# A change to a kernel

A Trainium2 kernel in raw Bass. Each change is traced through the code before it is run; then its result is given, and at the end why.

## The inputs

From the reference program:

~~~python
kernel_name = 'mk_gnn_ffn_d1_gnn_r32_4f9da9'
~~~

The reference program's inputs, by name, type and shape:

~~~text
x: float32 [3125, 256]
src: int32 [53125]
dst: int32 [53125]
L0_gnn_W_self: float32 [256, 256]
L0_gnn_W_neigh: float32 [256, 256]
L0_gnn_b: float32 [256]
L0_ffn_gate_w: float32 [256, 16]
L0_ffn_gate_b: float32 [16]
L0_ffn_w1: float32 [16, 256, 512]
L0_ffn_b1: float32 [16, 512]
L0_ffn_w2: float32 [16, 512, 256]
L0_ffn_b2: float32 [16, 256]
L0_ffn_gamma: float32 [256]
L0_ffn_beta: float32 [256]
~~~

## The kernel

This version passes the check below. Parts that the changes do not touch are left out, as marked.

~~~python
import concourse.bass as bass
from concourse import mybir
from contextlib import ExitStack
N = 3125
D = 256
E = 53125
NEXP = 16
F = 512
EPS = 1e-5
P = 128
KC = D // P
FC = F // P
BT = 125
NB = N // BT
GB = 5
NG = NB // GB
GT = GB * BT
ET = -(-E // P)
TPR = 8
ER = ET // TPR
# ... lines 21 to 24 left out
NIT = ET // RING
LAG = 2
AGGW = N + P + 9
FAR = 1.0e6
NWIN = -(-N // P)
# ... lines 30 to 38 stand in the diff
NTHR = -(-N // P)
def build(nc, x, src, dst, w_self, w_neigh, gnn_b, gate_w, gate_b, w1, b1, w2, b2, gamma, beta, out):
    f32, f16, i32, u32 = mybir.dt.float32, mybir.dt.float16, mybir.dt.int32, mybir.dt.uint32
    ALU = mybir.AluOpType
    ACT = mybir.ActivationFunctionType
    AX = mybir.AxisListType
    ctx = ExitStack()
    with ctx:
        def sb(name, shape, dt=f32):
            return ctx.enter_context(nc.sbuf_tensor(name, shape, dt))
        def sem(name):
            return ctx.enter_context(nc.semaphore(name))
        def dram(name, shape, dt=f32):
            return nc.dram_tensor(name, shape, dt, kind="Internal").ap()
# ... lines 53 to 59 stand in the diff
        AGG = sb("AGG", [P, KC + 1, AGGW])
        ident = sb("ident", [P, P])
        ident16 = sb("ident16", [P, P], f16)
        iota = sb("iota", [P, P])
        iotap = sb("iotap", [P, 1])
        iota16 = sb("iota16", [P, P], f16)
        ones16 = sb("ones16", [P, P], f16)
        bias_one = sb("bias_one", [1, BT])
# ... lines 68 to 71 left out
        gw = sb("gw", [P, KC, NEXP])
        brow = sb("brow", [1, D])
        gb_b = sb("gb_b", [BT, NEXP])
        beta_b = sb("beta_b", [BT, D])
        b1T = sb("b1T", [P, NEXP * FC])
        need = sb("need", [1, ER + 1])
        lg = sb("lg", [BT, NEXP])
        m8 = sb("m8", [BT, 8])
# ... lines 80 to 88 stand in the diff
            a = at[0]
            at[0] += words
            assert at[0] <= ARENA, at[0]
            return arena[:, a:a + words]
        pro = W2[:, :, :, :, :].rearrange("p e s c f -> p (e s c f)").bitcast(f32)
        X = pro[0:BT, 0:NB * D].rearrange("p (b d) -> p b d", d=D)
# ... lines 95 to 130 left out
        hx_x = part(D)
        hT = part(2 * KC * BT // 2).bitcast(f16).rearrange("p (a k t) -> p a k t", a=2, k=KC)
        deg = part(BT)
        meanT = part(KC * BT).rearrange("p (k t) -> p k t", t=BT)
        xx = part(2 * D).rearrange("p (a d) -> p a d", d=D)
        xh = part(D).bitcast(f16).rearrange("p (a d) -> p a d", d=D)
        xtT = part(KC * BT).rearrange("p (k t) -> p k t", t=BT)
        stats = part(6)[0:BT, :]
# ... lines 139 to 147 stand in the diff
        AFTER_GT = N + 1
        ag = [AFTER_GT]
        def spare(words):
            a = ag[0]
            ag[0] += words
            assert ag[0] <= (KC + 1) * AGGW, ag[0]
            return agg_f[:, a:a + words]
        wt = spare(NB * 2)[0:BT, :].rearrange("p (b k) -> p b k", k=2)
        dl = spare(NB)[0:BT, :]
        e1 = spare(NB)[0:BT, :]
        oh2 = spare(NB * 2 * NEXP)[0:BT, :].rearrange("p (b k e) -> p b k e", k=2, e=NEXP)
# ... lines 159 to 175 stand in the diff
        hr = part(2 * F).rearrange("p (s t) -> p s t", t=F)
        hh = part(2 * F // 2).bitcast(f16).rearrange("p (s t) -> p s t", t=F)
        hl = part(2 * F // 2).bitcast(f16).rearrange("p (s t) -> p s t", t=F)
        yo = part(4 * D).rearrange("p (s d) -> p s d", d=D)
        WPLACE = 2 * KC * F + 4 * FC * D
        agg_w = agg_f[:, AFTER_GT:AFTER_GT + WPLACE].bitcast(f16)
# ... lines 182 to 188 stand in the diff
        w2_f = W2[:, :, :, :, :].rearrange("p e s c f -> p (e s c f)").bitcast(f32)
        late = [f[:, s * GB * 2 * D:(s + 1) * GB * 2 * D] for f in (w1_f, w2_f) for s in range(6)]
        XX3 += late[0:NG - 1]
        XX3 = [z.rearrange("p (b a d) -> p b a d", a=2, d=D) for z in XX3]
        late = late[NG - 1:]
        Z = [z.rearrange("p (b k d) -> p b k d", k=2, d=D) for z in late[0:NG]]
        late = late[NG:]
        Y = [late[c // 2][:, c % 2 * GB * D:(c % 2 + 1) * GB * D].rearrange("p (b d) -> p b d", d=D) for c in range(NG)]
# ... lines 197 to 202 left out
        rstd3 = [part(GB)[0:BT, :] for _ in range(2)]
        nmr3 = [part(GB)[0:BT, :] for _ in range(2)]
        tmp3 = [part(GB)[0:BT, :] for _ in range(2)]
        PS = ctx.enter_context(nc.psum_tensor("PS", [P, 8, 512], f32))
        p_agg = [PS[:, b * (KC + 1):(b + 1) * (KC + 1), 0:P] for b in range(2)]
        p_hT = PS[:, 6, 0:KC * P].bitcast(f16).rearrange("p (a k t) -> p a k t", a=2, k=KC)
        p_xT = PS[:, 6, KC * P:2 * KC * P].rearrange("p (k t) -> p k t", t=P)
        p_x1 = PS[0:BT, 7, 0:D]
# ... lines 211 to 218 stand in the diff
        p_sum = [PS[0:BT, 3 * s:3 * s + 3, :].rearrange("p n (h d) -> p (n h) d", d=D) for s in range(2)]
        const_loaded = sem("const_loaded")
        consts_made = sem("consts_made")
        edges_loaded = sem("edges_loaded")
        edge_pads = sem("edge_pads")
        x_loaded = [sem(f"x_loaded{c}") for c in range(NG)]
# ... lines 225 to 245 left out
        adds_done = sem("adds_done")
# ... lines 247 to 250 left out
        w2_hi = sem("w2_hi")
        w2_lo = sem("w2_lo")
# ... lines 253 to 265 left out
        xx_stored = sem("xx_stored")
        xh_stored = sem("xh_stored")
        xtT_made = sem("xtT_made")
        xtT_copied = sem("xtT_copied")
        logits = sem("logits")
        logits_out = sem("logits_out")
# ... lines 272 to 283 stand in the diff
        ohs_made = sem("ohs_made")
        pos_made = sem("pos_made")
        counted = sem("counted")
# ... lines 287 to 293 stand in the diff
        meta_taken = sem("meta_taken")
        w1_copied = sem("w1_copied")
        w2_copied = sem("w2_copied")
        l1_done = sem("l1_done")
# ... lines 298 to 303 left out
        zx_loaded = [sem(f"zx_loaded{q}") for q in range(NG)]
# ... lines 305 to 317 left out
        DMA = 16
        def carry(engine):
            engine.sem_inc(waits_passed, 1)
        def counted_link(engine, signal, base):
            n = [0]
            def link(ins, alone=False):
                n[0] += 1
                ins.then_inc(signal, 1)
                engine.wait_ge(signal, base + n[0])
                if alone:
                    carry(engine)
# ... lines 329 to 337 left out
        def run_item(job, n, ahead, m):
            k = n + ahead
            if m is not None:
                job(k % 4, m + k // 4)
            elif 0 <= k < NITEM:
                job(k % 4, k // 4)
        block = ctx.enter_context(nc.Block())
        SPANS = [(0, LAG, "both", None), (LAG, LAG + 1, "both", "first"), (LAG + 1, NEXP - 1, "both", "block"),
# ... lines 346 to 353 stand in the diff
            rest = E - full * L
            sp.wait_ge(edge_pads, 3)
            for t, a in ((srow, src), (drow, dst), (drow2, dst)):
                sp.dma_start(t[0:full, :], a[0:full * L].rearrange("(r c) -> r c", c=L)).then_inc(edges_loaded, DMA)
                sp.dma_start(t[full:ER, 0:rest], a[full * L:E].rearrange("(r c) -> r c", r=1)).then_inc(edges_loaded, DMA)
            for c in range(NG):
                sp.dma_start(X[:, c * GB:(c + 1) * GB, :], x_b[c]).then_inc(x_loaded[c], DMA)
# ... lines 361 to 368 left out
            for c in range(NG):
# ... lines 370 to 373 left out
                sp.dma_start(h_b[c], H16[:, c * GB:(c + 1) * GB, :, :].rearrange("p b a d -> p b (a d)")).then_inc(h_stored, DMA)
            sp.wait_ge(h_stored, NG * DMA)
            sp.wait_ge(edge_out, 6)
            sp.sem_inc(w1_lo, 1)
            sp.sem_inc(w2_lo, 1)
            sp.sem_inc(hT_made, 1)
            sp.sem_inc(x1_made, 1)
            sp.sem_inc(xx_stored, DMA)
            sp.sem_inc(xh_stored, DMA)
            def block_load(j):
                sp.wait_ge(hT_made, j + 1)
                sp.dma_start(hx_h[0:BT, :, :], h_tab[bass.ds(j * BT, BT), :].rearrange("p (a d) -> p a d", a=2)).then_inc(hxh_loaded, DMA)
                sp.wait_ge(x1_made, j + 1)
                sp.dma_start(hx_x[0:BT, :], x[bass.ds(j * BT, BT), :]).then_inc(hxx_loaded, DMA)
            def block_store(j):
                sp.wait_ge(x1_ready, j + 1)
                sp.dma_start(xx_tab[bass.ds(j * BT, BT), :].rearrange("p (a d) -> p a d", a=2), xx[0:BT, :, :]).then_inc(xx_stored, DMA)
                sp.wait_ge(xt_lo, j + 1)
                carry(sp)
                sp.dma_start(xh_tab[bass.ds(j * BT, BT), :].rearrange("p (a d) -> p a d", a=2), xh[0:BT, :, :]).then_inc(xh_stored, DMA)
            for lo, hi, weights, own in SPANS:
                with sp.Fori(lo, hi) as i:
                    if weights == "both":
                        sp.wait_ge(w1_lo, i + 1)
                        sp.dma_start(wstg1.rearrange("p (k f) -> p k f", f=F),
                                     w1[bass.ds(i, 1), :, :].rearrange("e (k p) f -> p (e k) f", p=P)).then_inc(w1_loaded, DMA)
                        sp.wait_ge(w2_lo, i + 1)
                        sp.dma_start(wstg2.rearrange("p (c d) -> p c d", d=D),
                                     w2[bass.ds(i, 1), :, :].rearrange("e (c p) d -> p (e c) d", p=P)).then_inc(w2_loaded, DMA)
                    if weights == "last w1":
                        sp.wait_ge(w2_lo, NEXP)
                        sp.dma_start(wstg2.rearrange("p (k f) -> p k f", f=F),
                                     w1[NEXP - 1, :, :].rearrange("(k p) f -> p k f", p=P)).then_inc(w1_loaded, DMA)
                    if own:
                        block_load(i - LAG)
                    if own in ("block", "last"):
# ... lines 410 to 443 stand in the diff
            sp.wait_ge(w2_copied, NITEM)
            xx_load(1)
            for s in range(4):
                sp.wait_ge(yo_out[s], NITEM // 4 * DMA)
            for q in range(NG):
                if q >= 2:
                    xx_load(q)
                sp.dma_start(Z[q][0:BT, :, :, :],
                             z_tab[2 * q * GT:2 * (q + 1) * GT, :].rearrange("(b p k) d -> p b k d", p=BT, k=2)).then_inc(zx_loaded[q], DMA)
# ... lines 453 to 455 left out
            sp.wait_ge(out_stored, NG * DMA)
        @block.gpsimd
        def _(pool):
            g = nc.gpsimd
            g.iota(iota[:, :], [[1, P]], base=0, channel_multiplier=0, allow_small_or_imprecise_dtypes=True).then_inc(consts_made, 1)
            g.iota(iotap[:, :], [[0, 1]], base=0, channel_multiplier=1, allow_small_or_imprecise_dtypes=True).then_inc(consts_made, 1)
            g.iota(need[0:1, 1:ER + 1], [[BT, NIT], [0, 2]], base=-BT * (LAG - 1), channel_multiplier=0,
                   allow_small_or_imprecise_dtypes=True).then_inc(consts_made, 1)
            g.memset(ident[:, :], 0.0).then_inc(consts_made, 1)
            g.memset(lower[:, :], 0.0).then_inc(consts_made, 1)
            g.memset(bias_one[:, :], WSS).then_inc(consts_made, 1)
            g.memset(ones16[:, :], 1.0).then_inc(consts_made, 1)
# ... lines 468 to 470 left out
            g.affine_select(out=ident[:, :], in_=ident[:, :], compare_op=ALU.not_equal, fill=1.0,
                            base=0, pattern=[[-1, P]], channel_multiplier=1).then_inc(consts_made, 1)
            g.affine_select(out=lower[:, :], in_=lower[:, :], compare_op=ALU.is_ge, fill=1.0,
                            base=0, pattern=[[-1, BT]], channel_multiplier=1).then_inc(consts_made, 1)
            g.tensor_copy(iota16[:, :], iota[:, :]).then_inc(consts_made, 1)
            pool.wait_ge(consts_made, 11)
            g.tensor_copy(ident16[:, :], ident[:, :]).then_inc(consts_made, 1)
# ... lines 478 to 481 left out
            for c in range(POOL_LOW):
                bs = slice(c * GB, (c + 1) * GB)
                pool.wait_ge(h_hi, c + 1)
                g.tensor_tensor(H16[:, bs, 1, :], H[:, bs, :], H16[:, bs, 0, :], ALU.subtract).then_inc(h_lo, 1)
            pool.wait_ge(h_stored, NG * DMA)
            pool.wait_ge(flag_ready, 1)
            flag = pool.value_load(irregular[0:1, 0:1], min_val=0, max_val=1)
            with pool.If(flag == 1):
                with pool.Fori(0, NWIN) as w:
                    with pool.Fori(0, ER) as r:
                        pool.wait_ge(fb_staged, ER * w + r + 1)
                        carry(pool)
                        for j in range(TPR):
                            g.indirect_dma_start(msg[:, j // QT, j % QT, :, :].rearrange("p a d -> p (a d)"), None, h_tab[:, :],
                                                 bass.IndirectOffsetOnAxis(ap=stage[:, j // QT, j % QT:j % QT + 1], axis=0)
                                                 ).then_inc(fb_gathered[j], DMA)
            with pool.Fori(0, NIT) as i:
                for s in range(QR):
                    pool.wait_ge(stage_ready, QR * i + s + 1)
                    carry(pool)
                    for u in range(QT):
                        g.indirect_dma_start(msg[:, s, u, :, :].rearrange("p a d -> p (a d)"), None, h_tab[:, :],
# ... lines 504 to 536 stand in the diff
                    pool_step(s, m)
            for n in range(NITEM - 4, NITEM):
                pool_step(n)
            def add_x1(q):
                pool.wait_ge(scaled, q + 1)
                g.tensor_tensor(Y[q][0:BT, :, :], Y[q][0:BT, :, :], XX3[q][0:BT, :, 0, :], ALU.add).then_inc(out_ready, 1)
            def add_z(q):
                pool.wait_ge(zx_loaded[q], 2 * DMA)
                for bs in BANKED:
                    g.tensor_tensor(Z[q][0:BT, bs, 0, :], Z[q][0:BT, bs, 0, :], Z[q][0:BT, bs, 1, :], ALU.add).then_inc(z_added, 1)
# ... lines 547 to 553 left out
        def _(act):
            a = nc.scalar
            act.wait_ge(edge_T, 1)
            a.activation(srcT[:, 0:ET].rearrange("p (r j) -> p j r", j=TPR), PS[:, 0:TPR, 0:ER], ACT.Copy).then_inc(edge_out, 1)
            a.activation(relT[:, 0:ET].rearrange("p (r j) -> p j r", j=TPR), PS[:, 0:TPR, P:P + ER], ACT.Copy).then_inc(edge_out, 1)
            a.activation(base_row[0:1, :], PS[0:1, 0, 2 * P:2 * P + ER], ACT.Copy).then_inc(edge_out, 1)
            a.activation(b1T[:, :], PS[:, 2, 2 * P:2 * P + NEXP * FC], ACT.Copy).then_inc(edge_out, 1)
# ... lines 561 to 565 left out
            act.wait_ge(h_stored, NG * DMA)
# ... lines 567 to 575 left out
            def stage_quad(i, s):
                act.wait_ge(quads_done, QR * i + s + 1)
                a.activation(stage[:, s, :], srcT[:, bass.ds(RING * i + QT * s, QT)], ACT.Copy).then_inc(stage_ready, 1)
# ... lines 579 to 581 left out
            def xt_high(j):
                act.wait_ge(xt_made, j + 1)
                act.wait_ge(xh_stored, DMA * (j + 1))
# ... lines 585 to 588 left out
            for lo, hi, weights, first, second in LATE:
                with act.Fori(lo, hi) as i:
# ... lines 591 to 598 left out
                    if weights == "both":
                        act.wait_ge(w1_loaded, DMA * i)
                        a.activation(W1[:, bass.ds(i - 1, 1), 0, :, :].rearrange("p e k f -> p (e k f)"), wstg1, ACT.Copy, scale=WS1).then_inc(w1_hi, 1)
# ... lines 602 to 607 left out
                    if weights == "both":
                        act.wait_ge(w2_loaded, DMA * i)
                        a.activation(W2[:, bass.ds(i - 1, 1), 0, :, :].rearrange("p e c d -> p (e c d)"), wstg2, ACT.Copy, scale=WS2).then_inc(w2_hi, 1)
# ... lines 611 to 622 left out
            a.activation(W2[:, NEXP - 1, 0, :, :].rearrange("p c d -> p (c d)"), wstg3, ACT.Copy, scale=WS2).then_inc(w2_hi, 1)
            act.wait_ge(gT_made, 1)
            a.activation(gT, p_gT[:, 0:NB, 0:BT], ACT.Copy).then_inc(gT_copied, 1)
            def x_out(s, m):
# ... lines 627 to 629 left out
                a.activation(xT[:, s % 2, :, :, :], p_x16[s % 2], ACT.Copy).then_inc(x16_copied, 1)
# ... lines 631 to 640 left out
                n = 4 * m + s
                act.wait_ge(relu_done, n + 3)
                act.wait_ge(l2_done, n + 1)
                a.activation(hh[:, s % 2, :], hr[:, s % 2, :], ACT.Copy).then_inc(hi_split, 1)
# ... lines 645 to 651 stand in the diff
            act.wait_ge(items_ready, 1)
            act.sem_inc(relu_done, 2)
            act.sem_inc(yo_ready, 2)
            act.sem_inc(x16_copied, 4)
            def act_step(n, m=None):
                for job, ahead in ((x_out, 3), (relu, 2), (high, 2), (weigh, 0)):
                    run_item(job, n, ahead, m)
# ... lines 659 to 672 left out
        def _(pe):
# ... lines 674 to 685 left out
            pe.sem_inc(quads_done, QR)
# ... lines 687 to 731 left out
            for lo, hi, weights, own in SPANS:
                with pe.Fori(lo, hi) as i:
                    for s in range(QR):
                        if s % 2 == 0:
                            pe.wait_ge(adds_done, 2 * i + s // 2 + 1)
# ... lines 737 to 752 left out
            gate(NB - 2)
            turn_xt(NB - 1)
            gate(NB - 1)
            pe.wait_ge(ohs_made, 1)
# ... lines 757 to 775 stand in the diff
                ins.then_inc(x16_made, 1)
            def up(s, m):
                n = 4 * m + s
                pe.wait_ge(w1_copied, n + 1)
                pe.wait_ge(x16_copied, n + 5)
                pe.wait_ge(relu_done, n + 1)
                for c in range(FC):
                    terms = [(wa, xa, k) for wa, xa in ((0, 0), (0, 1), (1, 0)) for k in range(KC)]
# ... lines 784 to 797 left out
            pe.wait_ge(items_ready, 1)
            pe.wait_ge(gT_copied, 1)
            pe.sem_inc(l1_done, 2)
            pe.sem_inc(l2_done, 2)
# ... lines 802 to 812 left out
            pe.wait_ge(yo_ready, NITEM + 2)
# ... lines 814 to 826 left out
        def _(dve):
# ... lines 828 to 837 left out
            v.tensor_scalar(drowf, drowf, bmin, None, ALU.subtract).then_inc(rows_ready, 1)
            link(v.tensor_scalar(bmax, bmax, bmin, None, ALU.subtract))
            v.tensor_scalar(bad, bmax, float(P) - 0.5, None, ALU.is_gt).then_inc(rows_ready, 1)
# ... lines 841 to 855 left out
            for c in range(POOL_LOW, NG):
# ... lines 857 to 859 left out
                v.tensor_tensor(H16[:, bs, 1, :], H[:, bs, :], H16[:, bs, 0, :], ALU.subtract).then_inc(h_lo_dve, 1)
            dve.wait_ge(const_loaded, 7 * DMA)
            v.tensor_scalar(wn[:, :, :], wnf, WSS, None, ALU.mult).then_inc(edge_out, 1)
            link(v.tensor_scalar(ws[:, 0, :, :], wsf, WSS, None, ALU.mult))
            v.scalar_tensor_tensor(ws[:, 1, :, :], wsf, WSS, ws[:, 0, :, :], ALU.mult, ALU.subtract).then_inc(edge_out, 1)
# ... lines 865 to 873 left out
            def onehots(r, h, signal):
                v.tensor_tensor(oh[:, h, :, :], iota16[:, :].unsqueeze(1).to_broadcast([P, QT, P]),
                                relT[:, bass.ds(TPR * r + QT * h, QT)].unsqueeze(2).to_broadcast([P, QT, P]),
                                ALU.is_equal).then_inc(signal, 1)
            flag = dve.value_load(irregular[0:1, 0:1], min_val=0, max_val=1)
            with dve.If(flag == 1):
                dve.sem_inc(fb_done, 1)
                dve.sem_inc(fb_moved, 1)
                with dve.Fori(0, NWIN) as w:
                    with dve.Fori(0, ER) as r:
                        dve.wait_ge(fb_moved, 2 * w + 1)
                        base = dve.value_load(base_row[0:1, bass.ds(r, 1)], min_val=0, max_val=N)
# ... lines 886 to 891 left out
                        v.tensor_tensor(win, win, p_agg[0], ALU.add).then_inc(fb_done, 1)
                    dve.wait_ge(fb_done, ER * w + ER + 1)
                    v.tensor_scalar(relT[:, 0:ET], relT[:, 0:ET], -float(P), None, ALU.add).then_inc(fb_moved, 1)
                    v.tensor_scalar(base_row[0:1, :], base_row[0:1, :], float(P), float(N), ALU.add, ALU.min).then_inc(fb_moved, 1)
# ... lines 896 to 898 left out
            def quad_onehots(r, h, ahead):
                if ahead is not None:
                    dve.wait_ge(quads_done, ahead + 1 + QR)
                onehots(r, h, oh_ready)
            def add(i, g):
                r = 2 * i + g
                base = dve.value_load(base_row[0:1, bass.ds(r, 1)], min_val=0, max_val=N)
                dve.wait_ge(quads_done, 2 * r + 2 + QR)
                dve.wait_ge(adds_done, r + 2)
                win = AGG[:, :, bass.ds(base, P)]
                v.tensor_tensor(win, win, p_agg[g], ALU.add).then_inc(adds_done, 1)
            dve.sem_inc(adds_done, 2)
            quad_onehots(0, 0, None)
            quad_onehots(0, 1, None)
            def mean(j):
                link, _ = counted_link(dve, deg_step, 2 * j)
                link(v.tensor_scalar_max(deg, AGG[:, KC, bass.ds(j * BT, BT)], 1.0), alone=True)
                link(v.reciprocal(deg, deg))
                v.tensor_tensor(meanT, AGG[:, 0:KC, bass.ds(j * BT, BT)], deg.unsqueeze(1).to_broadcast([P, KC, BT]),
                                ALU.mult).then_inc(mean_made, 1)
            LN_STEPS = 15
            def x1_norm(j):
# ... lines 921 to 924 left out
                dve.wait_ge(xx_stored, DMA * (j + 1))
                v.scalar_tensor_tensor(x1, p_x1, 1.0 / WSS, hx_x[0:BT, :], ALU.mult, ALU.add).then_inc(x1_made, 1)
# ... lines 927 to 931 left out
                v.tensor_scalar(xt, x1, mv[:, 0:1], rstd, ALU.subtract, ALU.mult).then_inc(xt_made, 1)
                dve.wait_ge(xt_made, j + 1)
                v.tensor_tensor(x1, x1, beta_b[:, :], ALU.add).then_inc(x1_ready, 1)
                dve.sem_inc(ln_step, LN_STEPS - n[0])
            def xt_low(j):
                dve.wait_ge(xt_hi, j + 1)
                v.tensor_tensor(xh[0:BT, 1, :], xx[0:BT, 1, :], xh[0:BT, 0, :], ALU.subtract).then_inc(xt_lo, 1)
            def gate_out(j):
                dve.wait_ge(logits, j + 1)
                v.tensor_tensor(lg[:, :], p_lg, gb_b[:, :], ALU.add).then_inc(logits_out, 1)
                dve.wait_ge(logits_out, j + 1)
# ... lines 943 to 948 left out
                v.tensor_copy(val[:, bass.ds(j, 1), :].rearrange("p b k -> p (b k)"), m8[:, 0:2]).then_inc(top_out, 1)
                dve.wait_ge(top_step, 2 * j + 2)
                v.tensor_copy(idxf[:, bass.ds(j, 1), :].rearrange("p b k -> p (b k)"), i8[:, 0:2]).then_inc(top_out, 1)
            dve.sem_inc(top_out, 2)
            for lo, hi, weights, own in SPANS:
                with dve.Fori(lo, hi) as i:
# ... lines 955 to 957 left out
                    if own:
                        dve.wait_ge(adds_done, 2 * i + 3)
# ... lines 960 to 964 left out
                    if weights == "both":
                        dve.wait_ge(w1_hi, i + 1)
                        w = W1[:, bass.ds(i, 1), :, :, :].rearrange("p e a k f -> p (e a) (k f)")
                        v.scalar_tensor_tensor(w[:, 1, :], wstg1, WS1, w[:, 0, :], ALU.mult, ALU.subtract).then_inc(w1_lo, 1)
                    if weights == "last w1":
                        dve.wait_ge(w1_hi, NEXP)
                        w = W1[:, NEXP - 1, :, :, :].rearrange("p a k f -> p a (k f)")
                        v.scalar_tensor_tensor(w[:, 1, :], wstg2, WS1, w[:, 0, :], ALU.mult, ALU.subtract).then_inc(w1_lo, 1)
# ... lines 973 to 979 left out
                    if weights == "both":
                        dve.wait_ge(w2_hi, i + 1)
                        w = W2[:, bass.ds(i, 1), :, :, :].rearrange("p e a c d -> p (e a) (c d)")
                        v.scalar_tensor_tensor(w[:, 1, :], wstg2, WS2, w[:, 0, :], ALU.mult, ALU.subtract).then_inc(w2_lo, 1)
                    if own and own != "last":
                        x1_norm(i - LAG)
            dve.wait_ge(adds_done, ER + 2)
            mean(NB - 1)
            xt_low(NB - 2)
            gate_out(NB - 2)
# ... lines 990 to 1000 stand in the diff
            dve.wait_ge(top_out, 2 * NB + 2)
            v.tensor_tensor(dl, val[:, :, 1], val[:, :, 0], ALU.subtract).then_inc(delta, 1)
            link(v.tensor_tensor(oh2, iota[0:BT, 0:NEXP].unsqueeze(1).unsqueeze(1).to_broadcast([BT, NB, 2, NEXP]),
                                 idxf[:, :, :].unsqueeze(3).to_broadcast([BT, NB, 2, NEXP]), ALU.is_equal))
            link(v.tensor_tensor(by_expert(ohs), oh2[:, :, 0, :].rearrange("p b e -> p e b"),
                                 oh2[:, :, 1, :].rearrange("p b e -> p e b"), ALU.add))
            link(v.tensor_tensor_scan(incl, keep, ohs, 0.0, ALU.mult, ALU.add))
            v.tensor_tensor(excl, incl, ohs, ALU.subtract).then_inc(ohs_made, 1)
            dve.wait_ge(expd, 1)
# ... lines 1010 to 1066 stand in the diff
                v.tensor_copy(w1e[:, s % 2, :, :, :].rearrange("p a k f -> p (a k f)"),
                              W1[:, bass.ds(e, 1), :, :, :].rearrange("p e a k f -> p (e a k f)")).then_inc(w1_copied, 1)
                if not (isinstance(m, int) and m == 0):
                    dve.wait_ge(l2_done, 4 * (m - 1) + s + 3)
                v.tensor_copy(w2e[:, s, :, :, :].rearrange("p a c d -> p (a c d)"),
                              W2[:, bass.ds(e, 1), :, :, :].rearrange("p e a c d -> p (e a c d)")).then_inc(w2_copied, 1)
            def split(s, m):
# ... lines 1074 to 1083 stand in the diff
                for job, ahead in ((load_w, 3), (split, 2)):
                    run_item(job, n, ahead, m)
            for n in range(-3, 4):
                dve_step_of(n)
            with dve.Fori(1, NITEM // 4 - 1) as m:
# ... lines 1089 to 1093 left out
            link, _ = counted_link(dve, dve_step, base2)
            for q in range(NG + 1):
                if q < NG:
# ... lines 1097 to 1105 left out
                    v.scalar_tensor_tensor(nmr3[s], mv3[s][:, :, 0], -1.0, rstd3[s], ALU.mult, ALU.mult).then_inc(stats_made, 1)
                if q >= 1:
                    y = Y[q - 1][0:BT, :, :]
                    dve.wait_ge(normed, q)
                    v.tensor_tensor(y, y, gamma_b[:, :].unsqueeze(1).to_broadcast([BT, GB, D]), ALU.mult).then_inc(scaled, 1)
# ... lines 1111 to 1127 left out
~~~

## The check

Each version is built for the chip and then run in the instruction-level simulator with its race detector on. The run must end, and the outputs must be finite and agree with the reference within bounds. A version can fail by a data race, a semaphore race, a deadlock, NaN or inf, wrong values, a read of memory that it has not written, or a refusal by the build. The simulator fills memory that was never written with NaN and refuses most reads of bytes that still belong to an earlier tile.

## Change 1, to the kernel above

~~~diff
--- before.py
+++ after.py
@@ -30,9 +30,6 @@
 WSS = 16.0
 WS1 = 16.0
 WS2 = 64.0
-REG = 26 * P
-DUMMY = NEXP * REG
-ROW = D + 2
 NITEM = NEXP + (2 * N - NEXP) // P
 SKIP = 1 << 20
 ARENA = 7680
@@ -53,7 +50,6 @@
         h_tab = dram("h_tab", [N, 2 * D], f16)
         xh_tab = dram("xh_tab", [N, 2 * D], f16)
         xx_tab = dram("xx_tab", [N, 2 * D])
-        xs = dram("xs", [DUMMY + P, ROW])
         z_tab = dram("z_tab", [2 * N, D])
         W1 = sb("W1", [P, NEXP, 2, KC, F], f16)
         W2 = sb("W2", [P, NEXP, 2, FC, D], f16)
@@ -80,9 +76,10 @@
         i8 = sb("i8", [BT, 8], u32)
         val = sb("val", [BT, NB, 2])
         idxf = sb("idxf", [BT, NB, 2])
-        items = sb("items", [1, 2, NITEM], i32)
+        items = sb("items", [1, NITEM + 4], i32)
+        tok_of = sb("tok_of", [P, NITEM + 4], i32)
+        meta_of = sb("meta_of", [P, NITEM + 4, 2])
         irregular = sb("irregular", [1, 1], i32)
-        padrow = sb("padrow", [1, NEXP], i32)
         arena = sb("arena", [P, ARENA])
         at = [0]
         def part(words):
@@ -139,9 +136,10 @@
         mv = part(2)[0:BT, :]
         rstd, *tmp = [stats[:, c:c + 1] for c in range(3)]
         at[0] = 0
-        pay_w = part(NB * ROW)
-        pay = pay_w.rearrange("p (b w) -> p b w", w=ROW)
-        pay_i = pay_w.bitcast(i32).rearrange("p (b w) -> p b w", w=ROW)
+        BK = NB * 2
+        CH = BK // NG
+        oh_row = part(BK * P)[0:BT, :].rearrange("p (j c) -> p j c", c=P)
+        part(50)
         wstg3 = part(KC * F)
         agg_f = AGG[:, :, :].rearrange("p k c -> p (k c)")
         gT = agg_f[0:NEXP, 0:N].rearrange("p (b t) -> p b t", t=BT)
@@ -159,17 +157,21 @@
         prod = spare(NB * 2 * NEXP)[0:BT, :].rearrange("p (b k e) -> p b k e", k=2, e=NEXP)
         gates = spare(NB * NEXP)[0:BT, :].rearrange("p (b e) -> p b e", e=NEXP)
         ohs, incl, excl, keep = [spare(NEXP * NB // 2)[0:BT, :].bitcast(f16) for _ in range(4)]
-        posb = spare(NEXP * NB)[0:BT, :]
+        posb_w = spare(NEXP * NB)
+        posb = posb_w[0:BT, :]
         tokf = spare(NB * 2)[0:BT, :].rearrange("p (b k) -> p b k", k=2)
-        slotf = spare(NB * 2)[0:BT, :].rearrange("p (b k) -> p b k", k=2)
-        sloti = spare(NB * 2)[0:BT, :].bitcast(i32).rearrange("p (b k) -> p b k", k=2)
-        padt = spare(ROW)
-        ebase = spare(NEXP)[0:BT, :]
+        slotf = spare(BK)[0:BT, :]
+        rowf, itemf, wts = [spare(BK)[0:BT, :] for _ in range(3)]
+        sloti = spare(BK)[0:BT, :].bitcast(i32)
+        pv = [spare(CH * 2 * NITEM)[0:BT, :].rearrange("p (j a i) -> p j a i", a=2, i=NITEM) for _ in range(2)]
+        eq = [z.rearrange("p b k e -> p (b k e)")[:, 0:CH * NITEM].rearrange("p (j i) -> p j i", i=NITEM) for z in (prod, oh2)]
+        skip = posb_w[:, 0:NITEM]
         thr = spare(NTHR)
-        cmp1 = spare(NEXP * NTHR).rearrange("p (e k) -> p e k", k=NTHR)
+        cmp1 = posb_w[:, 0:NEXP * NTHR].rearrange("p (e k) -> p e k", k=NTHR)
         cnt, ntile, pincl, cmp2, scr = [spare(NEXP) for _ in range(5)]
         at[0] = 0
-        xsr = part(4 * ROW).rearrange("p (s w) -> p s w", w=ROW)
+        xsr = part(4 * D).rearrange("p (s w) -> p s w", w=D)
+        idx = part(4).bitcast(i32)
         xT = part(2 * 2 * KC * P // 2).bitcast(f16).rearrange("p (s a k t) -> p s a k t", s=2, a=2, k=KC)
         meta = part(4 * 2).rearrange("p (s w) -> p s w", w=2)
         b1e = part(2 * FC).rearrange("p (s c) -> p s c", c=FC)
@@ -182,7 +184,7 @@
         w1e = agg_w[:, 0:4 * KC * F].rearrange("p (s a k f) -> p s a k f", s=2, a=2, k=KC)
         w2e = agg_w[:, 4 * KC * F:2 * WPLACE].rearrange("p (s a c d) -> p s a c d", s=4, a=2, c=FC)
         at[0] = 0
-        part(4 * ROW + 4 * P + 2 * 4 + 2 * FC + 2 * F + 2 * F + 4 * D)
+        part(4 * D + 4 + 4 * P + 2 * 4 + 2 * FC + 2 * F + 2 * F + 4 * D)
         XX3 = [part(GB * 2 * D)]
         a = AFTER_GT + WPLACE
         w1_f = W1[:, :, :, :, :].rearrange("p e s c f -> p (e s c f)").bitcast(f32)
@@ -211,8 +213,9 @@
         p_lg = PS[0:BT, 7, D:D + NEXP]
         p_pos = PS[0:BT, 0, 0:NEXP * NB]
         p_gT = PS[0:NEXP, 1:8, :].rearrange("p n (h t) -> p (n h) t", t=P)
-        p_cnt = PS[:, 0, NB * NEXP:(NB + 1) * NEXP]
-        p_item = PS[0:1, 0, 0:2 * P].rearrange("p (a t) -> p a t", t=P)
+        p_cnt = PS[:, 1, 0:NEXP]
+        p_item = PS[0:1, 7, 2 * P:2 * P + NITEM]
+        p_meta = PS[:, 0, 0:2 * NITEM].rearrange("p (a i) -> p a i", a=2)
         p_x16 = [PS[:, s, 0:256].bitcast(f16).rearrange("p (a k t) -> p a k t", a=2, k=KC) for s in range(2)]
         p_h = [PS[:, 2 + s, :] for s in range(2)]
         p_y = [PS[:, 4 + s, 0:D] for s in range(2)]
@@ -272,12 +275,18 @@
         top_step = sem("top_step")
         top_out = sem("top_out")
         tok_made = sem("tok_made")
-        pay_loaded = sem("pay_loaded")
-        meta_made = sem("meta_made")
+        slots_made = sem("slots_made")
+        oh_row_made = sem("oh_row_made")
+        pv_made = sem("pv_made")
+        eq_made = sem("eq_made")
+        gate_step = sem("gate_step")
+        chunk_done = sem("chunk_done")
+        tok_of_made = sem("tok_of_made")
+        meta_of_made = sem("meta_of_made")
+        idx_made = sem("idx_made")
         gates_made = sem("gates_made")
         gT_made = sem("gT_made")
         gT_copied = sem("gT_copied")
-        scattered = [sem(f"scattered{h}") for h in range(2)]
         tail_loaded = sem("tail_loaded")
         delta = sem("delta")
         expd = sem("expd")
@@ -287,7 +296,6 @@
         item_cols = sem("item_cols")
         item_T = sem("item_T")
         items_ready = sem("items_ready")
-        padded = sem("padded")
         xs_in = [sem(f"xs_in{s}") for s in range(4)]
         x16_made = sem("x16_made")
         x16_copied = sem("x16_copied")
@@ -346,8 +354,6 @@
                  (NEXP - 1, NEXP, "last w1", "block"), (NEXP, NIT - 1, None, "block"), (NIT - 1, NIT, None, "last")]
         LATE = [(0, 1, None, False, False), (1, LAG + 1, "both", False, False), (LAG + 1, LAG + 2, "both", True, False),
                 (LAG + 2, NEXP, "both", True, True), (NEXP, NEXP + 1, "last w1", True, True), (NEXP + 1, NIT, None, True, True)]
-        HALF_NB = NB // 2
-        PARTS = [range(0, HALF_NB), range(HALF_NB, NB)]
         @block.sync
         def _(sp):
             full = ER - 1
@@ -410,34 +416,17 @@
                         block_store(i - LAG - 1)
             block_load(NB - 1)
             block_store(NB - 2)
-            sp.wait_ge(adds_done, ER + 2)
-            for c in range(NG):
-                if c == NG - 1:
-                    block_store(NB - 1)
-                    sp.wait_ge(logits_out, NB)
-                    sp.wait_ge(xx_stored, (NB + 1) * DMA)
-                sp.wait_ge(xh_stored, (GB * (c + 1) + 1) * DMA)
-                sp.dma_start(pay_w.bitcast(f16).rearrange("p (b w) -> p b w", w=2 * ROW)[0:BT, c * GB:(c + 1) * GB, 0:2 * D],
-                             xh_tab[c * GT:(c + 1) * GT, :].rearrange("(b p) d -> p b d", p=BT)).then_inc(pay_loaded, DMA)
+            block_store(NB - 1)
+            sp.wait_ge(logits_out, NB)
+            sp.wait_ge(xx_stored, (NB + 1) * DMA)
+            sp.wait_ge(xh_stored, (NB + 1) * DMA)
             sp.dma_start(wstg3.rearrange("p (c d) -> p c d", d=D),
                          w2[NEXP - 1, :, :].rearrange("(c p) d -> p c d", p=P)).then_inc(w2_loaded, DMA)
-            sp.wait_ge(items_ready, 1)
-            with sp.Fori(0, NEXP) as e:
-                row = sp.value_load(padrow[0:1, bass.ds(e, 1)], min_val=0, max_val=NEXP * REG - P)
-                sp.dma_start(xs[bass.ds(row, P), :], padt).then_inc(padded, DMA)
-            sp.dma_start(xs[DUMMY:DUMMY + P, :], padt).then_inc(padded, DMA)
-            sp.wait_ge(padded, (NEXP + 1) * DMA)
-            for h in range(2):
-                sp.wait_ge(scattered[h], 2 * len(PARTS[h]) * DMA)
             def xx_load(q):
                 sp.dma_start(XX3[q][0:BT, :, :, :],
                              xx_tab[q * GT:(q + 1) * GT, :].rearrange("(b p) (a d) -> p b a d", p=BT, a=2)).then_inc(zx_loaded[q], DMA)
-            with sp.Fori(0, NITEM // 4) as m:
-                for s in range(4):
-                    row = sp.value_load(items[0:1, 1, bass.ds(4 * m + s, 1)], min_val=0, max_val=DUMMY)
-                    sp.wait_ge(x16_copied, 4 * m + s + 1)
-                    sp.wait_ge(meta_taken, 4 * m + s + 1)
-                    sp.dma_start(xsr[:, s, :], xs[bass.ds(row, P), :]).then_inc(xs_in[s], DMA)
+            sp.wait_ge(w2_lo, NEXP + 1)
+            sp.wait_ge(gT_copied, 1)
             xx_load(0)
             sp.dma_start(b2s, b2).then_inc(tail_loaded, DMA)
             sp.dma_start(gamma_b, gamma.rearrange("(a d) -> a d", a=1).to_broadcast([BT, D])).then_inc(tail_loaded, DMA)
@@ -504,33 +493,45 @@
                                              bass.IndirectOffsetOnAxis(ap=stage[:, s, u:u + 1], axis=0)
                                              ).then_inc(gathered[s], DMA)
             pool.wait_ge(mean_made, NB)
-            g.iota(ebase, [[REG, NEXP]], base=0, channel_multiplier=0, allow_small_or_imprecise_dtypes=True).then_inc(tok_made, 1)
-            g.iota(tokf, [[2 * BT, NB], [1, 2]], base=0, channel_multiplier=2, allow_small_or_imprecise_dtypes=True).then_inc(tok_made, 1)
-            for k in range(2):
-                for h in range(2):
-                    pool.wait_ge(meta_made, 2 * k + h + 1)
-                    if k == 0:
-                        pool.wait_ge(pay_loaded, NG * DMA)
-                    carry(pool)
-                    for b in PARTS[h]:
-                        g.indirect_dma_start(xs[:, :], bass.IndirectOffsetOnAxis(ap=sloti[:, b, k:k + 1], axis=0),
-                                             pay[0:BT, b, :], None).then_inc(scattered[h], DMA)
+            g.iota(tokf, [[2 * BT, NB], [1, 2]], base=1, channel_multiplier=2, allow_small_or_imprecise_dtypes=True).then_inc(tok_made, 1)
+            pool.wait_ge(slots_made, 1)
+            g.tensor_tensor(oh2, oh2, wt.unsqueeze(3).to_broadcast([BT, NB, 2, NEXP]), ALU.mult).then_inc(gate_step, 1)
+            pool.wait_ge(gate_step, 1)
+            g.tensor_tensor(gates, oh2[:, :, 0, :], oh2[:, :, 1, :], ALU.add).then_inc(gates_made, 1)
+            pool.wait_ge(tok_made, 1)
+            tok1 = tokf.rearrange("p b k -> p (b k)")
+            for c in range(NG):
+                js = slice(c * CH, (c + 1) * CH)
+                pool.wait_ge(eq_made, c + 1)
+                if c >= 2:
+                    pool.wait_ge(chunk_done, c - 1)
+                g.tensor_tensor(pv[c % 2][:, :, 0, :], eq[c % 2], tok1[:, js].unsqueeze(2).to_broadcast([BT, CH, NITEM]), ALU.mult).then_inc(pv_made, 1)
+                g.tensor_tensor(pv[c % 2][:, :, 1, :], eq[c % 2], wts[:, js].unsqueeze(2).to_broadcast([BT, CH, NITEM]), ALU.mult).then_inc(pv_made, 1)
+            def fetch(s, m):
+                n = 4 * m + s
+                pool.wait_ge(x16_copied, n + 1)
+                carry(pool)
+                g.tensor_copy(idx[:, s:s + 1], tok_of[:, bass.ds(n, 1)]).then_inc(idx_made, 1)
+                pool.wait_ge(idx_made, n + 1)
+                carry(pool)
+                g.indirect_dma_start(xsr[:, s, :].bitcast(f16), None, xh_tab[:, :],
+                                     bass.IndirectOffsetOnAxis(ap=idx[:, s:s + 1], axis=0)).then_inc(xs_in[s], DMA)
             def take(s, m):
-                pool.wait_ge(xs_in[s], DMA * (m + 1))
                 if not (isinstance(m, int) and m == 0):
                     pool.wait_ge(yo_out[s], DMA * m)
                 carry(pool)
-                g.tensor_copy(meta[:, s, :], xsr[:, s, D:D + 2]).then_inc(meta_taken, 1)
+                g.tensor_copy(meta[:, s, :], meta_of[:, bass.ds(4 * m + s, 1), :].rearrange("p n w -> p (n w)")).then_inc(meta_taken, 1)
             def send(s, m):
                 pool.wait_ge(yo_ready, 4 * m + s + 3)
                 carry(pool)
                 g.indirect_dma_start(z_tab[:, :], bass.IndirectOffsetOnAxis(ap=meta[:, s, 0:1].bitcast(i32), axis=0),
                                      yo[:, s, :], None, bounds_check=2 * N - 1, oob_is_err=False).then_inc(yo_out[s], DMA)
             def pool_step(n, m=None):
-                for job, ahead in ((send, 0), (take, 2)):
+                for job, ahead in ((fetch, 4), (send, 0), (take, 2)):
                     run_item(job, n, ahead, m)
-            pool.sem_inc(meta_taken, 4)
-            for n in range(-2, 4):
+            pool.wait_ge(tok_of_made, 1)
+            pool.wait_ge(meta_of_made, 2)
+            for n in range(-4, 4):
                 pool_step(n)
             with pool.Fori(1, NITEM // 4 - 1) as m:
                 for s in range(4):
@@ -645,7 +646,7 @@
             def weigh(s, m):
                 n = 4 * m + s
                 act.wait_ge(l2_done, n + 3)
-                act.wait_ge(meta_taken, n + 5)
+                act.wait_ge(meta_taken, n + 1)
                 if not (isinstance(m, int) and m == 0):
                     act.wait_ge(yo_out[s], DMA * m)
                 a.activation(yo[:, s, :], p_y[s % 2], ACT.Copy, scale=meta[:, s, 1:2]).then_inc(yo_ready, 1)
@@ -757,19 +758,25 @@
             t.matmul(p_cnt, ones16[0:BT, :], incl.rearrange("p (e b) -> p e b", b=NB)[:, :, NB - 1], start=True, stop=True).then_inc(counted, 1)
             t.matmul(p_pos, lower16[:, :], ohs, start=True, stop=False)
             t.matmul(p_pos, ones16[0:BT, 0:BT], excl, start=False, stop=True).then_inc(pos_made, 1)
+            pe.wait_ge(item_cols, 1)
+            t.transpose(p_item, scr[0:NITEM, 0:1], ident[0:NITEM, 0:NITEM]).then_inc(item_T, 1)
+            for c in range(NG):
+                pe.wait_ge(oh_row_made, c + 1)
+                pe.wait_ge(pv_made, 2 * (c + 1))
+                for j in range(CH):
+                    ins = t.matmul(p_meta, oh_row[:, c * CH + j, :], pv[c % 2][:, j, :, :],
+                                   start=(c == 0 and j == 0), stop=(c == NG - 1 and j == CH - 1))
+                ins.then_inc(chunk_done, 1)
             pe.wait_ge(gates_made, 1)
+            pe.wait_ge(items_ready, 1)
             for b in range(NB):
                 ins = t.transpose(p_gT[:, b, 0:BT], gates[:, b, :], ident[0:BT, 0:BT])
             ins.then_inc(gT_made, 1)
-            pe.wait_ge(item_cols, 1)
-            for c in range(2):
-                ins = t.transpose(p_item[:, c, 0:NITEM], scr[0:NITEM, c:c + 1], ident[0:NITEM, 0:NITEM])
-            ins.then_inc(item_T, 1)
             def turn(s, m):
                 n = 4 * m + s
                 pe.wait_ge(xs_in[s], DMA * (m + 1))
                 pe.wait_ge(x16_copied, n + 3)
-                v = xsr[:, s, 0:D].bitcast(f16).rearrange("p (a k h) -> p a k h", a=2, k=KC)
+                v = xsr[:, s, :].bitcast(f16).rearrange("p (a k h) -> p a k h", a=2, k=KC)
                 for h in range(2):
                     for k in range(KC):
                         ins = t.transpose(p_x16[s % 2][:, h, k, :], v[:, h, k, :], ident16[:, :])
@@ -990,11 +997,9 @@
             dve.wait_ge(mean_made, NB)
             link, n1 = counted_link(dve, dve_step, n0[0])
             by_expert = lambda ap: ap.rearrange("p (e b) -> p e b", b=NB)
-            v.memset(padt, 0.0)
             v.tensor_scalar(thr, iota[:, 0:NTHR], float(P), None, ALU.mult)
             link(v.memset(keep, 1.0))
-            v.memset(by_expert(keep)[:, :, 0], 0.0)
-            link(v.memset(padt.bitcast(i32)[:, D:D + 1], SKIP))
+            link(v.memset(by_expert(keep)[:, :, 0], 0.0))
             x1_norm(NB - 1)
             xt_low(NB - 1)
             gate_out(NB - 1)
@@ -1010,57 +1015,57 @@
             link(v.tensor_scalar_add(dl, e1, 1.0))
             link(v.reciprocal(wt[:, :, 0], dl))
             link(v.tensor_tensor(wt[:, :, 1], e1, wt[:, :, 0], ALU.mult))
-            dve.wait_ge(tok_made, 2)
+            link(v.tensor_scalar(wts, wt.rearrange("p b k -> p (b k)"), 1.0 / WS2, None, ALU.mult))
+            dve.wait_ge(counted, 1)
+            link(v.tensor_copy(cnt, p_cnt))
+            link(v.tensor_tensor(cmp1, cnt.unsqueeze(2).to_broadcast([P, NEXP, NTHR]),
+                                 thr.unsqueeze(1).to_broadcast([P, NEXP, NTHR]), ALU.is_gt))
+            link(v.tensor_reduce(ntile, cmp1, AX.X, ALU.add))
+            link(v.tensor_tensor_scan(pincl, ones16[:, 0:NEXP], ntile, 0.0, ALU.mult, ALU.add))
+            link(v.tensor_tensor(cmp2, pincl, ntile, ALU.subtract))
+            link(v.tensor_scalar(cmp2, cmp2, float(P), None, ALU.mult))
             dve.wait_ge(pos_made, 1)
-            link(v.tensor_tensor(by_expert(posb), by_expert(p_pos), ebase[:, :].unsqueeze(2).to_broadcast([BT, NEXP, NB]), ALU.add))
-            at_of = by_expert(posb).rearrange("p e b -> p b e")
-            def slots(k):
-                link(v.tensor_tensor(prod[:, :, k, :], oh2[:, :, k, :], at_of, ALU.mult))
-                link(v.tensor_reduce(slotf[:, :, k], prod[:, :, k, :], AX.X, ALU.add))
-                link(v.tensor_copy(sloti[:, :, k], slotf[:, :, k]))
-            slots(0)
+            link(v.tensor_tensor(by_expert(posb), by_expert(p_pos), cmp2[0:BT, :].unsqueeze(2).to_broadcast([BT, NEXP, NB]), ALU.add))
+            link(v.tensor_tensor(prod, oh2, by_expert(posb).rearrange("p e b -> p b e").unsqueeze(2).to_broadcast([BT, NB, 2, NEXP]), ALU.mult))
+            link(v.tensor_reduce(slotf.rearrange("p (b k) -> p b k", k=2), prod, AX.X, ALU.add))
+            link(v.tensor_copy(sloti, slotf))
+            link(v.tensor_scalar(sloti, sloti, P.bit_length() - 1, None, ALU.logical_shift_right))
+            link(v.tensor_copy(itemf, sloti))
             dve.wait_ge(quads_done, 2 * ER + QR)
             dve.wait_ge(xx_stored, (NB + 1) * DMA)
             dve.wait_ge(xh_stored, (NB + 1) * DMA)
-            for k in range(2):
-                for h in range(2):
-                    if k == 1:
-                        dve.wait_ge(scattered[h], len(PARTS[h]) * DMA)
-                    bh = slice(PARTS[h][0], PARTS[h][-1] + 1)
-                    v.tensor_copy(pay_i[0:BT, bh, D], tokf[:, bh, k])
-                    v.tensor_scalar(pay[0:BT, bh, D + 1], wt[:, bh, k], 1.0 / WS2, None, ALU.mult).then_inc(meta_made, 1)
-                if k == 0:
-                    slots(1)
-                    link(v.tensor_tensor(prod, oh2, wt.unsqueeze(3).to_broadcast([BT, NB, 2, NEXP]), ALU.mult))
-                    v.tensor_tensor(gates, prod[:, :, 0, :], prod[:, :, 1, :], ALU.add).then_inc(gates_made, 1)
-                    dve.wait_ge(counted, 1)
-                    link(v.tensor_copy(cnt, p_cnt))
-                    link(v.tensor_tensor(cmp1, cnt.unsqueeze(2).to_broadcast([P, NEXP, NTHR]),
-                                         thr.unsqueeze(1).to_broadcast([P, NEXP, NTHR]), ALU.is_gt))
-                    link(v.tensor_reduce(ntile, cmp1, AX.X, ALU.add))
-                    link(v.tensor_tensor_scan(pincl, ones16[:, 0:NEXP], ntile, 0.0, ALU.mult, ALU.add))
-                    link(v.tensor_scalar(cmp2, pincl, iotap[:, :], None, ALU.is_le))
-                    v.tensor_reduce(scr[:, 2:3], cmp2, AX.X, ALU.add)
-                    link(v.tensor_tensor(cmp2, cmp2, pincl, ALU.mult))
-                    link(v.tensor_reduce(scr[:, 3:4], cmp2, AX.X, ALU.max))
-                    link(v.tensor_tensor(scr[:, 4:5], iotap[:, :], scr[:, 3:4], ALU.subtract))
-                    link(v.tensor_scalar(scr[:, 5:6], scr[:, 2:3], float(REG), -float(DUMMY), ALU.mult, ALU.add))
-                    link(v.scalar_tensor_tensor(scr[:, 6:7], scr[:, 4:5], float(P), scr[:, 5:6], ALU.mult, ALU.add))
-                    link(v.tensor_scalar(scr[:, 7:8], scr[:, 2:3], float(NEXP) - 0.5, None, ALU.is_lt))
-                    link(v.tensor_tensor(scr[:, 8:9], scr[:, 6:7], scr[:, 7:8], ALU.mult))
-                    link(v.tensor_scalar_add(scr[:, 1:2], scr[:, 8:9], float(DUMMY)))
-                    v.tensor_scalar_min(scr[:, 0:1], scr[:, 2:3], float(NEXP - 1)).then_inc(item_cols, 1)
-                    v.tensor_tensor(padrow[:, :], cnt[0:1, :], ebase[0:1, :], ALU.add)
+            v.scalar_tensor_tensor(rowf, itemf, -float(P), slotf, ALU.mult, ALU.add).then_inc(slots_made, 1)
+            dve.wait_ge(slots_made, 1)
+            link(v.tensor_scalar(cmp2, pincl, iotap[:, :], None, ALU.is_le))
+            link(v.tensor_reduce(scr[:, 2:3], cmp2, AX.X, ALU.add))
+            v.tensor_scalar_min(scr[:, 0:1], scr[:, 2:3], float(NEXP - 1)).then_inc(item_cols, 1)
+            for c in range(NG):
+                js = slice(c * CH, (c + 1) * CH)
+                if c == 1:
+                    dve.wait_ge(gates_made, 1)
+                if c >= 2:
+                    dve.wait_ge(pv_made, 2 * (c - 1))
+                v.tensor_tensor(eq[c % 2], iota[0:BT, 0:NITEM].unsqueeze(1).to_broadcast([BT, CH, NITEM]),
+                                itemf[:, js].unsqueeze(2).to_broadcast([BT, CH, NITEM]), ALU.is_equal).then_inc(eq_made, 1)
+                v.tensor_tensor(oh_row[:, js, :], iota[0:BT, :].unsqueeze(1).to_broadcast([BT, CH, P]),
+                                rowf[:, js].unsqueeze(2).to_broadcast([BT, CH, P]), ALU.is_equal).then_inc(oh_row_made, 1)
+                if c == 0:
                     dve.wait_ge(item_T, 1)
-                    v.tensor_copy(items[:, :, :], p_item[:, :, 0:NITEM]).then_inc(items_ready, 1)
-                    dve.wait_ge(items_ready, 1)
-                    dve.wait_ge(w2_hi, NEXP)
-                    w = W2[:, NEXP - 1, :, :, :].rearrange("p a c d -> p a (c d)")
-                    v.scalar_tensor_tensor(w[:, 1, :], wstg3, WS2, w[:, 0, :], ALU.mult, ALU.subtract).then_inc(w2_lo, 1)
+                    v.tensor_copy(items[:, 0:NITEM], p_item).then_inc(items_ready, 1)
+            dve.wait_ge(chunk_done, NG)
+            link(v.tensor_scalar(tok_of[:, 0:NITEM], p_meta[:, 0, :], -1.0, 0.0, ALU.add, ALU.max))
+            v.tensor_scalar(tok_of[:, 0:NITEM], tok_of[:, 0:NITEM], 1, None, ALU.logical_shift_right).then_inc(tok_of_made, 1)
+            link(v.tensor_scalar(skip, p_meta[:, 0, :], 0.5, float(SKIP), ALU.is_lt, ALU.mult))
+            v.scalar_tensor_tensor(meta_of[:, 0:NITEM, 0].bitcast(i32), p_meta[:, 0, :], -1.0, skip, ALU.add, ALU.add).then_inc(meta_of_made, 1)
+            v.tensor_copy(meta_of[:, 0:NITEM, 1], p_meta[:, 1, :]).then_inc(meta_of_made, 1)
+            dve.wait_ge(w2_hi, NEXP)
+            w = W2[:, NEXP - 1, :, :, :].rearrange("p a c d -> p a (c d)")
+            v.scalar_tensor_tensor(w[:, 1, :], wstg3, WS2, w[:, 0, :], ALU.mult, ALU.subtract).then_inc(w2_lo, 1)
+            dve.wait_ge(items_ready, 1)
             base2 = n0[0] + n1[0]
             def load_w(s, m):
                 n = 4 * m + s
-                e = dve.value_load(items[0:1, 0, bass.ds(n, 1)], min_val=0, max_val=NEXP - 1)
+                e = dve.value_load(items[0:1, bass.ds(n, 1)], min_val=0, max_val=NEXP - 1)
                 dve.wait_ge(l1_done, n + 1)
                 dve.wait_ge(relu_done, n + 1)
                 v.tensor_copy(b1e[:, s % 2, :], b1T[:, bass.ds(e * FC, FC)])
@@ -1074,10 +1079,7 @@
                 n = 4 * m + s
                 dve.wait_ge(hi_split, n + 1)
                 v.tensor_tensor(hl[:, s % 2, :], hr[:, s % 2, :], hh[:, s % 2, :], ALU.subtract).then_inc(h_split, 1)
-            for h in range(2):
-                dve.wait_ge(scattered[h], 2 * len(PARTS[h]) * DMA)
             dve.wait_ge(gT_made, 1)
-            dve.wait_ge(padded, (NEXP + 1) * DMA)
             dve.wait_ge(w2_lo, NEXP + 1)
             dve.sem_inc(h_split, 2)
             def dve_step_of(n, m=None):
~~~

### Trace

1. Hunks in order.
- Constants: REG, DUMMY and ROW go.
- DRAM `xs` goes.
- `items` becomes [1,68]; `tok_of` [128,68] and `meta_of` [128,68,2] are new; `padrow` goes.
- Arena: `pay` becomes `oh_row` (50×128 words) plus `part(50)`.
- AGG spares: `rowf`, `itemf`, `wts`, `pv`, `eq`, `skip`; `cmp1` moves onto `posb_w`. Item-phase arena: `xsr` is narrower, `idx` is new.
- PSUM: `p_cnt` to bank 1, `p_item` to bank 7, `p_meta` in bank 0.
- Semaphores: nine added, five names removed (`scattered` was two). HALF_NB and PARTS go.
- sp: pay loads, padding and item loads go; early tail loads gated by `w2_lo` and `gT_copied`.
- pool: gates, `pv` and `fetch` added, `take` changed. act: `meta_taken` offset.
- PE: `p_item` transpose, `p_meta` matmuls, new gates order. DVE: routing rewritten.

2. Sizes. NITEM = 16 + 6234//128 = 64, BK = 50, CH = 10. The arena holds 6400 + 50 + 1024 = 7474 of 7680 words, so `wstg3` stays at 6450. AGG has 3·3262 = 9786 words. The spares from 3126 are 50+25+25+800+800+400+800+400+50+50+150+50+2560+25+80 = 6265, ending at 9391, so the assert holds. New SBUF tensors grow by about 512 bytes per partition net. W1, W2, AGG and the arena alone take 200,936 bytes against about 208 KiB usable; lines 68 to 71 are left out, so the exact total cannot be formed.

3. Item phase layout: xsr 1024, idx 4, xT 512, meta 8, b1e 8, hr 1024, hh and hl 1024, yo 1024 make 4628, matching the new `part(...)`. `XX3[0]` is 4628 to 7188, over the tail of `oh_row` and over `wstg3`. Can `xx_load(0)` now land too soon? `sp.wait_ge(w2_lo, NEXP + 1)` needs 17: one from sp, fifteen from the loop, one from the last DVE split. That split follows `chunk_done` 5 and reads `wstg3`; both old tenants are finished.

4. `b2s` and `gamma_b` also load earlier; their placement is in omitted lines. If they follow WPLACE at 9270, they meet the end of `pv[1]`, `thr` and `scr`. The PE has then read all of `pv` (`chunk_done`) and `scr` (`item_T`), and DVE is past its own uses before the seventeenth `w2_lo`.

5. Removed sp waits before the `wstg3` load: `adds_done` and `pay_loaded`. `block_store(NB - 1)` waits for `x1_ready` of block 24, which DVE makes after its own `dve.wait_ge(adds_done, ER + 2)`. Order survives. `oh_row` writes follow DVE's waits on `quads_done`, `xx_stored` and `xh_stored`, and gate_out(24).

6. Arithmetic. Thresholds 0,128,… give `ntile` = ceil(cnt/128); `cmp2` is the exclusive prefix times 128; `slotf` is base plus position. Shift by 7 gives the item and slotf − 128·item the row. `tokf` with base 1 is 2t+k+1, so an empty cell stays 0. `tok_of` = max(v−1,0)>>1 = t, or 0 for padding. Metadata is v−1, or 2^20−1 for padding, above the bound 2N−1 and so skipped. Padding weight is 0, and the gathered row 0 is finite. Each cell has at most one contribution, so the sum is one product.

7. Operands. The matmul has lhsT [125,128], rhs [125,2,64], out [128,2,64], 128 columns in bank 0. The `prod` multiply reads `posb` with steps 1, 0, 25 over three free dims. Is that too many? The Trainium skill describes a dim-0 partition and separate step pairs for later dims, with three-dimensional patterns for tensor_tensor; three free dims fit on that reading. Pool touches no PSUM in the new code. The PSUM-reading DVE instructions have one PSUM input each.

8. PSUM banks. DVE reads `p_cnt` in bank 1 while PE may write `p_pos` in bank 0; no overlap. `p_meta` starts after `oh_row_made` 1, which follows DVE's read of `p_pos`. `p_item` in bank 7 follows `item_cols`, after DVE read `p_lg` and `p_x1`. `p_gT` covers banks 1 to 7, so it could hit `p_item` and `p_cnt`; `pe.wait_ge(items_ready, 1)` follows both reads. `p_x16[0]` shares bank 0 with `p_meta`: turn(0) waits `xs_in`, fetch waits `meta_of_made` 2, after DVE's reads of `p_meta`. No other open accumulation group in bank 0 clears its has_written bits; the Trainium skill's per-bank clearing rule is respected.

9. Chunk ring, c = 0, 2, 4. eq[0] overlays `prod`, already reduced by DVE. At c=1, eq[1] overlays `oh2`, and DVE waits `gates_made`. At c=2 DVE waits `pv_made` 2; at c=4, 6. `pv[0]` at c=2 waits `chunk_done` 1, at c=4 waits 3. Pool's in-place `oh2` product and its sum are separated by `gate_step`, as the Trainium skill asks of consecutive Pool instructions only across cores. The cycle DVE→pool→PE has no back edge: at c=0 DVE waits `item_T`, and PE needs only `item_cols`, already issued.

10. Ring of fetches. act gives `x16_copied` 4 at the start. fetch 0..3 need 1..4. fetch 4 needs 5, so x_out(0) done and slot 0 transposed. A middle trip, m=7, s=2: ahead 4 gives fetch(2,8), n=34, needing 35, hence x_out(30). The last loop trip m=14 fetches 60..63; the tail skips k ≥ 64. `idx_made` rises in order, and the index slot is free because its previous gather was consumed by PE. `xh_tab` is fully stored, by `xh_stored` before `slots_made`.

11. Could the coupling of fetch and send on Pool hang? Pool step n does fetch(n+4), send(n), take(n+2). act's x_out(n+3) needs fetch(n+3) from Pool step n−1, behind send(n−2), which needs weigh(n−2) earlier on act. PE's step order is in omitted lines; an offset of 3 or 4 still leaves only older work required. No cycle appears.

12. `meta_taken`: the initial 4 is gone, and weigh waits n+1, which is take n. take overwrites `meta[s]` only after `yo_out[s]` reaches 16m, so both act's scale and the scatter's index read are past. `load_w` overwrites spares after `gT_made`, `chunk_done` and `w2_lo`. `skip` is read and overwritten on DVE in order, with the `w2_lo` wait between.

13. The forecast is a pass. The riskiest new access is the gather into `xsr` over the old `oh_row`, closed by `pool.wait_ge(meta_of_made, 2)` behind `dve.wait_ge(chunk_done, NG)`. Residual doubt lies with the SBUF total and the omitted placements.

Verdict before the run: it passes the check (chance of passing: 77 in 100).

### Result

The version passed the check.

## Why change 1 passed

A near version read memory that it had not written, or went out of bounds:

~~~text
RuntimeError: Attempt to read data for sbuf tensor tok_of (id: 32) accessed memory that's uninitialized
~~~

From that version to this one:

~~~diff
--- before.py
+++ after.py
@@ -528,9 +528,9 @@
                                      yo[:, s, :], None, bounds_check=2 * N - 1, oob_is_err=False).then_inc(yo_out[s], DMA)
             def pool_step(n, m=None):
-                for job, ahead in ((fetch, 6), (send, 0), (take, 2)):
+                for job, ahead in ((fetch, 4), (send, 0), (take, 2)):
                     run_item(job, n, ahead, m)
             pool.wait_ge(tok_of_made, 1)
             pool.wait_ge(meta_of_made, 2)
-            for n in range(-6, 4):
+            for n in range(-4, 4):
                 pool_step(n)
             with pool.Fori(1, NITEM // 4 - 1) as m:
~~~

The place most easily broken is how far `fetch` runs ahead. `tok_of` has `NITEM + 4` = 68 columns, but DVE writes only `tok_of[:, 0:NITEM]`, 64 of them. Inside the hardware loop `run_item` calls `job(k % 4, m + k // 4)` with no bound. Its test `0 <= k < NITEM` serves only the unrolled steps, where `m is None`. The lead in `(fetch, 4)` is therefore what keeps the loop in range.

The loop runs `pool.Fori(1, NITEM // 4 - 1)`, so its last trip is m = 14. With lead 4 and s = 3, k = 7, giving slot 3, m + 1 = 15 and item 63, the last written column. The unrolled tail then skips k = 64 to 67.

With lead 6, s = 2 gives k = 8, slot 0, m + 2 = 16 and item 64. With s = 3 it is item 65. `g.tensor_copy(idx[:, s:s + 1], tok_of[:, bass.ds(n, 1)])` then reads columns that no line printed here writes. The message names `tok_of` as uninitialized, and the differing lines change only this lead and the matching prologue start.

The extra columns keep the read inside the tensor, so the failure is an unwritten read. The deciding rule, that memory must be written before it is read, is the check's own; the index range comes from the code.

The trace in hindsight. The forecast was right. Step 10 decided it: "The last loop trip m=14 fetches 60..63; the tail skips k ≥ 64." It did not set the 68 declared columns against the 64 written.

Step 5 is false: it lists "`adds_done` and `pay_loaded`" as removed sp waits. sp only incremented `pay_loaded`; pool waited on it.

Step 9 is false: "has no back edge". DVE waits `pv_made` and pool waits `chunk_done` from c = 2, each for chunk c−2, so the edges reach older chunks only.

Step 13 named a different riskiest access.

Steps 2, 4 and 11 rested partly on left-out lines. The pass settles the SBUF total and, in the simulator, the omitted placements and step order; a chip was not run.

To carry over. When a pipeline's lead changes, compute the last index of the hardware loop's last trip against the columns written, not the columns allocated, because here the bound test covers only the unrolled steps.
